# A change to a kernel

A Trainium2 kernel in raw Bass. Each change is traced through the code before it is run; then its result is given, and at the end why.

## The inputs

From the reference program:

~~~python
kernel_name = 'mk_gnn_ffn_d1_gnn_r32_ab21f8'
~~~

The reference program's inputs, by name, type and shape:

~~~text
x: float32 [3125, 256]
src: int32 [50000]
dst: int32 [50000]
L0_gnn_eps: float32 [1]
L0_gnn_W1: float32 [256, 512]
L0_gnn_b1: float32 [512]
L0_gnn_W2: float32 [512, 256]
L0_gnn_b2: float32 [256]
L0_gnn_gamma: float32 [256]
L0_gnn_beta: float32 [256]
L0_ffn_router_w: float32 [32, 256]
L0_ffn_router_b: float32 [32]
L0_ffn_W1: float32 [32, 256, 64]
L0_ffn_b1: float32 [32, 64]
L0_ffn_W2: float32 [32, 64, 256]
L0_ffn_b2: float32 [32, 256]
~~~

## The kernel

This version passes the check below. Parts that the changes do not touch are left out, as marked.

~~~python
from contextlib import ExitStack
import concourse.bass as bass
from concourse import mybir
ALU = mybir.AluOpType
ACT = mybir.ActivationFunctionType
AX = mybir.AxisListType
F32 = mybir.dt.float32
F16 = mybir.dt.float16
I32 = mybir.dt.int32
P = 128
LN_EPS = 1e-5
BN_EPS = 1e-5
# ... lines 13 to 15 left out
QUAD = 4
BPS = 2 * QUAD
STEPS = 10
GN = STEPS * BPS * W
# ... lines 20 to 23 left out
    def link(ins):
        count[0] += 1
        ins.then_inc(sem, 1)
        eng.wait_ge(sem, count[0])
# ... lines 28 to 34 left out
def gnn_moe_kernel(nc, x, src, dst, eps, gw1, gb1, gw2, gb2, gamma, beta, rw, rb, ew1, eb1, ew2, eb2, out):
    N, D = x.shape
    E = src.shape[0]
    H = gw1.shape[1]
    NE, _, EH = ew1.shape
    T = ceil_div(N, P)
# ... lines 41 to 44 left out
    GROUPS = ceil_div(N, GN)
    NP = GROUPS * GN
    BLOCKS = NP // W
    BC = ceil_div(BLOCKS, P)
    Z = T * W
    ZP = Z + 1
    CHUNKS = (N + NE * (P - 1)) // P
# ... lines 52 to 55 left out
    by_expert = nc.dram_tensor("by_expert", [CHUNKS * P, D], F32, kind="Internal").ap()
    slots_out = nc.dram_tensor("slots_out", [CHUNKS * P, D], F32, kind="Internal").ap()
    top = ExitStack()
    def sb(name, shape, dt, ctx=top):
        return ctx.enter_context(nc.sbuf_tensor(name, shape, dt))
    def psum(name, shape, dt, ctx):
        return ctx.enter_context(nc.psum_tensor(name, shape, dt))
    def sem(name, ctx):
        return ctx.enter_context(nc.semaphore(name))
    with top:
        ident = sb("ident", [P, P], F32)
        ones16 = sb("ones16", [P, P], F16)
        xt = sb("xt", [P, T, D], F32)
        xs = sb("xs", [P, T, D], F32)
# ... lines 70 to 96 left out
        dve, act_, pe_, pool_ = nc.vector, nc.scalar, nc.tensor, nc.gpsimd
# ... lines 98 to 103 left out
        def turn_row(c, turned_ps):
            for i in range(2):
                last = pe_.transpose(turned_ps[:, i, c * P:(c + 1) * P], rowsf[:, c, i, :], ident[:])
            return last
        def unpack_rows(link, c0, c1, counted=None):
# ... lines 109 to 125 left out
        BATCH = 4
        batches = [(t, min(BATCH, T - t)) for t in range(0, T, BATCH)]
        def turn_self(pe, i, selfT, self_turned, self_kept):
            t0, n = batches[i]
            if i >= 1:
                pe.wait_ge(self_kept, KD * i)
            for k in range(KD):
                for j in range(n):
                    last = pe_.transpose(selfT[:, k, j * P:(j + 1) * P], xs[:, t0 + j, k * P:(k + 1) * P], ident[:])
            last.then_inc(self_turned, 1)
        def keep_self(act, i, selfT, self_turned, self_kept):
            t0, n = batches[i]
            act.wait_ge(self_turned, i + 1)
            for k in range(KD):
                act_.activation(hT[:, k, t0 * P:(t0 + n) * P], selfT[:, k, 0:n * P], ACT.Copy,
                                scale=selfw[:]).then_inc(self_kept, 1)
        class Pass:
            def __init__(self, tag, ctx):
# ... lines 144 to 150 left out
                self.s_oh, self.s_built, self.s_at, self.s_ax, self.s_h = self.sems
            def onehots(self, vec, step, u, wait):
                if wait:
                    vec.wait_ge(self.s_built, step - 1)
                for to, n, vals in ((self.zoh, ZP, z2), (self.soh, P, slo2)):
                    dve.tensor_tensor(
# ... lines 157 to 160 left out
                        ALU.is_equal).then_inc(self.s_oh, 1)
            def add(self, vec, g):
                vec.wait_ge(self.s_ax, g + 1)
                for k in range(KD):
                    cols = hT[:, k, g * GN:(g + 1) * GN]
                    dve.scalar_tensor_tensor(out=cols, in0=self.h_ps[:, g % 2, k, 0:GN], scalar=1.0 / XSCALE,
                                             in1=cols, op0=ALU.mult, op1=ALU.add).then_inc(self.s_h, 1)
            def vector_group(self, vec, g, self_kept=None):
                self.onehots(vec, g * STEPS, 0, g > 0)
                self.onehots(vec, g * STEPS + 1, 1, g > 0)
                if g == 2 and self_kept is not None:
                    vec.wait_ge(self_kept, KD * len(batches))
                if g >= 2:
                    self.add(vec, g - 2)
                with vec.Fori(1, STEPS // 2) as i:
                    self.onehots(vec, i * 2 + g * STEPS, 0, True)
                    self.onehots(vec, i * 2 + g * STEPS + 1, 1, True)
            def build(self, pe, step, u, wait):
                pe.wait_ge(self.s_oh, 2 * step + 2)
                if wait:
                    pe.wait_ge(self.s_at, 2 * step - 2)
                for b in range(BPS):
                    last = pe_.matmul(self.build_ps[:, u, b // QUAD, (b % QUAD) * ZP:(b % QUAD + 1) * ZP],
                                      self.soh[:, u, b, :], self.zoh[:, u, b, :], start=True, stop=True)
                last.then_inc(self.s_built, 1)
            def sums(self, g, t, start, stop):
                for k in range(KD):
                    for part in range(2):
                        last = pe_.matmul(
                            self.h_ps[:, g % 2, k, 0:GN],
                            xhl[:, bass.ds(t, 1), part, k * P:(k + 1) * P].rearrange("p a b -> p (a b)"),
# ... lines 192 to 198 stand in the diff
                    if g >= 1:
                        if u == 0:
                            if first:
                                pe.wait_ge(self.s_at, 2 * STEPS * g)
                            if first and g >= 3:
                                pe.wait_ge(self.s_h, KD * (g - 2))
                            if g == 1 and split_ready is not None:
# ... lines 206 to 211 stand in the diff
                self.pair(pe, g, 0, True, False, split_ready)
                with pe.Fori(1, STEPS // 2 - 1) as i:
                    self.pair(pe, g, i, False, False, split_ready)
                self.pair(pe, g, STEPS // 2 - 1, False, True, split_ready)
            def keep(self, act, g, i, u):
                act.wait_ge(self.s_built, g * STEPS + 2 * i + u + 1)
                for q in range(2):
                    to = self.at[:, g % 2, :, bass.ds((2 * i + u) * BPS * W + q * QUAD * W, QUAD * W)]
                    fr = self.build_ps[:, u, q, 0:QUAD * ZP].rearrange("p (b z) -> p b z", z=ZP)[:, :, 0:Z]
                    act_.activation(to.rearrange("p t (b r) -> p b t r", r=W),
                                    fr.rearrange("p b (t r) -> p b t r", r=W), ACT.Copy).then_inc(self.s_at, 1)
            def scalar_group(self, act, g):
                if g >= 2:
                    act.wait_ge(self.s_ax, g - 1)
                with act.Fori(0, STEPS // 2) as i:
                    self.keep(act, g, i, 0)
                    self.keep(act, g, i, 1)
        with ExitStack() as ctx:
            headi = sb("headi", [EPART, 1], I32, ctx)
# ... lines 231 to 247 left out
            one = Pass("", ctx)
# ... lines 249 to 267 left out
            s_turnedk = sem("turned_rows_kept", ctx)
# ... lines 269 to 275 left out
            s_xs = sem("xs_ready", ctx)
            s_hi = sem("hi_ready", ctx)
            s_lo = sem("lo_ready", ctx)
            s_selfw = sem("self_weight_ready", ctx)
            s_selfT = sem("self_turned", ctx)
            s_self = sem("self_kept", ctx)
# ... lines 282 to 284 left out
            def _(sp):
# ... lines 286 to 294 left out
                sp.dma_start(xt[0:LAST, T - 1, :], x[(T - 1) * P:N, :]).then_inc(s_x[XG - 1], 16)
                sp.dma_start(epsT[:], eps.rearrange("(a b) -> a b", a=1).broadcast_to([P, 1])).then_inc(s_eps, 16)
# ... lines 297 to 306 left out
                ):
                    sp.dma_start(sbuf, dram, allow_slow_non_contiguous=True).then_inc(s_w, 16)
                sp.wait_ge(s_w, 16 * 9)
            @block.gpsimd
            def _(pool):
# ... lines 312 to 314 left out
                pool_.memset(ones16[:], 1.0).then_inc(s_const, 1)
                pool_.memset(xt[:, T - 1, :], 0.0).then_inc(s_tail, 1)
# ... lines 317 to 329 left out
                pool_.memset(ones32[:], 1.0).then_inc(s_late, 1)
# ... lines 331 to 333 left out
                for i in range(XG):
                    pool.wait_ge(s_hi, i + 1)
                    t, n = i * XT, XT
                    pool_.tensor_tensor(xhl[:, t:t + n, 1, :], xs[:, t:t + n, :], xhl[:, t:t + n, 0, :],
                                        ALU.subtract).then_inc(s_lo, 1)
            @block.tensor
            def _(pe):
                pe.wait_ge(s_hb, 1)
                pe.wait_ge(s_const, 3)
                for c in range(BC):
                    last = pe_.matmul(counts_ps[:, c:c + 1], heads_below[:, c * P:(c + 1) * P],
                                      ones16[0:EPART, 0:1], start=True, stop=True)
                last.then_inc(s_hc, 1)
                pe.wait_ge(s_late, 3)
                for c in range(BC):
# ... lines 349 to 360 stand in the diff
                pe.wait_ge(s_found, 1)
                pe.wait_ge(one.s_at, 2 * STEPS * GROUPS)
                pe_.matmul(one.build_ps[0:1, 0, 0, 0:1], foundp[:], ones32[:], start=True, stop=True)\
                   .then_inc(s_sum, 1)
                one.tensor_group(pe, GROUPS)
            @block.scalar
            def _(act):
                def keep_row(c):
# ... lines 369 to 371 left out
                    s = slice(c * P, (c + 1) * P)
                    act_.activation(dstT[:, s], turned_ps[:, 0, s], ACT.Copy).then_inc(s_turnedk, 1)
                    act_.activation(srcT[:, s], turned_ps[:, 1, s], ACT.Copy).then_inc(s_turnedk, 1)
# ... lines 375 to 377 left out
                for g in range(XG):
                    if g + 1 < BC:
                        keep_row(g + 1)
                    act.wait_ge(s_xs, (g + 1) * XT)
                    act_.activation(xhl[:, g * XT:(g + 1) * XT, 0, :], xs[:, g * XT:(g + 1) * XT, :],
# ... lines 383 to 391 stand in the diff
                link = chained(vec, s_dve)
                def group_stats(g):
                    vec.wait_ge(s_x[g], 16 if g < XG - 1 else 32)
                    for t in range(g * XT, (g + 1) * XT):
                        dve.bn_stats(stats[:, t, :], xt[:, t, :]).then_inc(s_stats, 1)
# ... lines 397 to 399 left out
                dve.tensor_scalar(heads_below[:], thr[0:EPART, :], head[:], None, ALU.is_gt).then_inc(s_hb, 1)
                vec.wait_ge(s_hc, 1)
                link(dve.tensor_scalar(line[:], counts_ps[:, 0:BC], -1.0, 0.0, ALU.add, ALU.max))
                dve.tensor_copy(linei[:], line[:]).then_inc(s_line, 1)
                group_stats(0)
                for c in range(BC):
                    vec.wait_ge(s_lines[c], 16)
                    dve.tensor_scalar(junk[:, c, :], lines[:, c, :], thrc[:, c:c + 1], 0.0, ALU.is_lt, ALU.add,
                                      accum_out=below[:, c:c + 1]).then_inc(s_cnt, 1)
                    vec.wait_ge(s_cnt, c + 1)
                    link(dve.scalar_tensor_tensor(out=start[:, c:c + 1], in0=line[:, c:c + 1], scalar=float(EK),
                                                  in1=below[:, c:c + 1], op0=ALU.mult, op1=ALU.add))
# ... lines 412 to 416 left out
                for t in range(T):
                    last = dve.bn_aggr(mv[:, t, :], stats[:, t, :])
                link(last)
                dve.tensor_scalar(var[:], mv[:, :, 1], LN_EPS, None, ALU.add).then_inc(s_var, 1)
                vec.wait_ge(s_eps, 16)
                dve.tensor_scalar(selfw[:], epsT[:], 1.0, 1.0 / XSCALE, ALU.add, ALU.mult).then_inc(s_selfw, 1)
# ... lines 423 to 425 left out
                def layernorm(a, b):
                    for t in range(a, b):
                        dve.tensor_scalar(xs[:, t, :], xt[:, t, :], mv[:, t, 0:1], rstd[:, t:t + 1],
                                          ALU.subtract, ALU.mult).then_inc(s_xs, 1)
                layernorm(0, T)
                vec.wait_ge(s_turnedk, 2)
# ... lines 432 to 435 left out
                vec.wait_ge(s_turnedk, 2 * ahead)
                unpack_rows(link, 1, ahead)
                one.vector_group(vec, 1, s_self)
                vec.wait_ge(s_turnedk, 2 * BC)
                unpack_rows(link, ahead, BC)
                dve.tensor_reduce(foundp[:], found[:], AX.X, ALU.add).then_inc(s_found, 1)
# ... lines 442 to 444 left out
                dve.tensor_copy(total[:], one.build_ps[0:1, 0, 0, 0:1]).then_inc(s_totalled, 1)
# ... lines 446 to 452 left out
        with nc.If(everything != E):
            nc.all_engine_barrier()
            with ExitStack() as ctx:
                selfT = psum("selfT_again", [P, KD, 512], F32, ctx)
                s_selfT = sem("self_turned_again", ctx)
                s_self = sem("self_kept_again", ctx)
# ... lines 459 to 477 left out
            with nc.Fori(0, ceil_div(E, P)) as i:
                with ExitStack() as ctx:
# ... lines 480 to 483 left out
                    with nc.Block() as block:
# ... lines 485 to 490 left out
                        def _(pe):
                            pe.wait_ge(s_rowsf, 1)
                            for c in range(BC):
                                last = turn_row(c, turned_ps)
# ... lines 495 to 535 left out
        with ExitStack() as ctx:
# ... lines 537 to 571 left out
            def _(pe):
                def up(g, wait):
                    for m in range(KH):
                        if wait:
                            pe.wait_ge(s_relu, (g - 1) * KH + m + 1)
                        for k in range(KD):
                            last = pe_.matmul(up_ps[:, m, 0:GN], w1[:, k, m * P:(m + 1) * P],
                                              hT[:, k, bass.ds(g * GN, GN)], start=(k == 0), stop=(k == KD - 1))
                        last.then_inc(s_up, 1)
                def down(g, u, wait):
                    if wait:
                        pe.wait_ge(s_kept, (g - 1) * KD)
                    for f in range(KD):
                        for m in range(KH):
                            if f == 0:
                                pe.wait_ge(s_relu, g * KH + m + 1)
                            last = pe_.matmul(down_ps[:, u, f, 0:GN], w2[:, m, f * P:(f + 1) * P],
# ... lines 589 to 618 left out
            def _(vec):
                def keep(g, u, n):
                    for f in range(KD):
                        vec.wait_ge(s_down, g * KD + f + 1)
                        dve.tensor_scalar(hT[:, f, bass.ds(g * GN, GN)], down_ps[:, u, f, 0:GN], b2[:, f:f + 1],
                                          None, ALU.add).then_inc(s_kept, 1)
                    for f in range(KD):
                        vec.wait_ge(s_kept, g * KD + f + 1)
                        dve.bn_stats(bstats[:, f, bass.ds(g, 1), :].rearrange("p a b -> p (a b)"),
                                     hT[:, f, bass.ds(g * GN, n)]).then_inc(s_stat, 1)
# ... lines 629 to 633 left out
        onehot = sb("onehot", [P, T, NE], F16)
        row = sb("row", [P, T], I32)
        expert = sb("expert", [1, CHUNKS], I32)
        LB = 5
        NB = T // LB
        BN_ = LB * P
        HB = BN_ // 2
        with ExitStack() as ctx:
# ... lines 642 to 651 left out
            rstd2 = sb("rstd2", [P, T], F32, ctx)
            tmp2 = sb("tmp2", [P, T], F32, ctx)
            xT = sb("xT", [P, 2, KD, BN_], F32, ctx)
# ... lines 655 to 693 stand in the diff
            s_rootB = sem("bn_root", ctx)
            s_scale = sem("bn_scale", ctx)
# ... lines 696 to 709 left out
            s_oh = sem("onehot_ready", ctx)
            s_bef = sem("before_ready", ctx)
            s_rank = sem("ranks_done", ctx)
            s_new = sem("new_pages_known", ctx)
# ... lines 714 to 719 stand in the diff
            block = ctx.enter_context(nc.Block())
# ... lines 721 to 727 stand in the diff
                    pool_.iota(to, pattern, base=base, channel_multiplier=mult,
                               allow_small_or_imprecise_dtypes=True).then_inc(s_c, 1)
                pool_.affine_select(out=valid[:], in_=ones16[:, 0:NE], compare_op=ALU.is_gt, fill=0.0, base=LAST,
                                    pattern=[[0, NE]], channel_multiplier=-1).then_inc(s_c, 1)
                pool_.affine_select(out=upper[:], in_=ones16[:], compare_op=ALU.is_gt, fill=0.0, base=0,
# ... lines 733 to 742 stand in the diff
                    pool.wait_ge(s_oh, b + 1)
                    for t in range(b * LB, (b + 1) * LB):
                        pool.wait_ge(s_bef, t + 1)
                        pool_.tensor_tensor(before[:, t + 1, :], before[:, t, :], onehot[:, t, :],
                                            ALU.add).then_inc(s_bef, 1)
                def dispatch(b):
                    pool.wait_ge(s_row, b + 1)
                    for t in range(b * LB, (b + 1) * LB):
                        n = P if t < T - 1 else LAST
                        pool_.indirect_dma_start(
                            by_expert, bass.IndirectOffsetOnAxis(ap=row[0:n, t:t + 1], axis=0),
# ... lines 754 to 760 stand in the diff
                def turn_y(b):
                    pe.wait_ge(s_bn, KD * (b + 1))
                    for t in range(b * LB, (b + 1) * LB):
                        if t >= 2:
                            pe.wait_ge(s_x1, t - 1)
                        for k in range(KD):
                            last = pe_.transpose(y_ps[:, t % 2, k * P:(k + 1) * P], hT[:, k, t * P:(t + 1) * P],
                                                 ident[:])
                        last.then_inc(s_yT, 1)
                def turn_x(b):
                    for t in range(b * LB, (b + 1) * LB):
                        pe.wait_ge(s_xn, t + 1)
                        if t >= 2:
                            pe.wait_ge(s_xTk, t - 1)
                        for k in range(KD):
                            last = pe_.transpose(x_ps[:, t % 2, k * P:(k + 1) * P], xs[:, t, k * P:(k + 1) * P],
                                                 ident[:])
                        last.then_inc(s_xT, 1)
                def logits(b):
# ... lines 780 to 782 left out
                    for i in range(2):
                        for k in range(KD):
                            last = pe_.matmul(l_ps[:, i, 0:HB], rwT[:, k, :], xT[:, b % 2, k, i * HB:(i + 1) * HB],
                                              start=(k == 0), stop=(k == KD - 1))
                    last.then_inc(s_l, 1)
                def turn_logits(b):
                    pe.wait_ge(s_lk, b + 1)
                    if b >= 1:
                        pe.wait_ge(s_oh, b)
                    for j in range(LB):
                        last = pe_.transpose(lt_ps[:, j * NE:(j + 1) * NE], lT[:, b % 2, j * P:(j + 1) * P],
                                             ident[0:NE, 0:NE])
                    last.then_inc(s_lT, 1)
                def rank(b):
                    pe.wait_ge(s_bef, (b + 1) * LB + 1)
# ... lines 798 to 837 stand in the diff
                act_.activation(rootB[:], varB[:], ACT.Sqrt).then_inc(s_rootB, 1)
                act.wait_ge(s_scale, 1)
                def apply_bn(b):
                    for k in range(KD):
                        cols = hT[:, k, b * BN_:(b + 1) * BN_]
# ... lines 843 to 848 left out
                def normalise(b):
                    act.wait_ge(s_r2, b + 1)
                    for t in range(b * LB, (b + 1) * LB):
                        act_.activation(xs[:, t, :], xt[:, t, :], ACT.Identity, bias=nmr2[:, t:t + 1],
# ... lines 853 to 861 left out
                def keep_logits(b):
                    act.wait_ge(s_l, b + 1)
                    if b >= 2:
                        act.wait_ge(s_lT, b - 1)
                    act_.activation(lT[:, b % 2, :].rearrange("p (i n) -> p i n", i=2), l_ps[:, :, 0:HB],
                                    ACT.Identity, bias=rbT[:]).then_inc(s_lk, 1)
# ... lines 868 to 871 left out
                normalise(0)
                for b in range(NB):
# ... lines 874 to 881 stand in the diff
            def _(vec):
                link = chained(vec, s_dve)
                for k in range(KD):
                    last = dve.bn_aggr(mvB[:, k, :], bstats[:, k, :, :].rearrange("p g s -> p (g s)"))
                link(last)
                dve.tensor_scalar(varB[:], mvB[:, :, 1], BN_EPS, None, ALU.add).then_inc(s_varB, 1)
                vec.wait_ge(s_rootB, 1)
                rsqrt(link, dve, scaleB[:], rootB[:], varB[:], tmpB[:])
                link(dve.tensor_tensor(scaleB[:], scaleB[:], gam[:], ALU.mult))
                link(dve.tensor_tensor(tmpB[:], mvB[:, :, 0], scaleB[:], ALU.mult))
                dve.tensor_tensor(shiftB[:], bet[:], tmpB[:], ALU.subtract).then_inc(s_scale, 1)
                def residual(b):
                    for t in range(b * LB, (b + 1) * LB):
                        vec.wait_ge(s_yT, t + 1)
                        dve.tensor_tensor(xt[:, t, :], xt[:, t, :], y_ps[:, t % 2, 0:D], ALU.add)\
                           .then_inc(s_x1, 1)
                        if t > b * LB:
                            vec.wait_ge(s_x1, t)
                            dve.bn_stats(st2[:, t - 1, :], xt[:, t - 1, :]).then_inc(s_st2, 1)
                    t = (b + 1) * LB - 1
                    vec.wait_ge(s_x1, t + 1)
                    dve.bn_stats(st2[:, t, :], xt[:, t, :]).then_inc(s_st2, 1)
# ... lines 904 to 907 left out
                    ts = slice(b * LB, (b + 1) * LB)
                    dve.tensor_scalar(var2[:, ts], mv2[:, ts, 1], LN_EPS, None, ALU.add).then_inc(s_var2, 1)
                def rstd_of(b):
                    ts = slice(b * LB, (b + 1) * LB)
                    vec.wait_ge(s_root2, b + 1)
                    rsqrt(link, dve, rstd2[:, ts], root2[:, ts], var2[:, ts], tmp2[:, ts])
                    dve.scalar_tensor_tensor(out=nmr2[:, ts], in0=mv2[:, ts, 0], scalar=-1.0, in1=rstd2[:, ts],
                                             op0=ALU.mult, op1=ALU.mult).then_inc(s_r2, 1)
# ... lines 916 to 997 stand in the diff
        SLOTS = 2 * HALF
        WS = 4
        RC = CHUNKS // SLOTS
        assert CHUNKS % SLOTS == 0
        page_bound = [((b + 1) * BN_ + NE * (P - 1)) // P for b in range(NB)]
        with ExitStack() as ctx:
# ... lines 1004 to 1016 left out
            s_u = sem("expert_up", ctx)
            s_uk = sem("expert_relu", ctx)
# ... lines 1019 to 1027 stand in the diff
                halves = ceil_div(page_bound[b], HALF)
                pool.wait_ge(s_st[0], 16 * ceil_div(halves, 2))
                pool.wait_ge(s_st[1], 16 * (halves // 2))
                for t in range(b * LB, (b + 1) * LB):
                    n = P if t < T - 1 else LAST
# ... lines 1033 to 1052 stand in the diff
                    return dram.rearrange("(q p) d -> p q d", p=P)[:, bass.ds(r * SLOTS + h * HALF, HALF), :]
                def load(r, h, later):
                    if later:
                        sp.wait_ge(s_t, r * SLOTS + (h + 1) * HALF - SLOTS)
                    sp.dma_start(xg[:, h * HALF:(h + 1) * HALF, :], pages_of(by_expert, r, h))\
                      .then_inc(s_in[h], 16)
                def store(r, h):
                    sp.wait_ge(s_dk, r * SLOTS + (h + 1) * HALF)
                    sp.dma_start(pages_of(slots_out, r, h), og[:, h * HALF:(h + 1) * HALF, :])\
# ... lines 1062 to 1064 left out
                with sp.Fori(0, RC - 1) as r:
                    load(r + 1, 0, True)
                    store(r, 0)
                    load(r + 1, 1, True)
# ... lines 1069 to 1079 stand in the diff
                    if i % HALF == 0:
                        pe.wait_ge(s_in[i // HALF], (c - i) * (16 // SLOTS) + 16)
                    if later or i >= 2:
                        pe.wait_ge(s_tk, c - 1)
                    for k in range(KD):
                        last = pe_.transpose(t_ps[:, i % 2, k * P:(k + 1) * P],
                                             xg[:, i, :].rearrange("p (d k) -> p k d", k=KD)[:, k, :], ident[:])
                    last.then_inc(s_t, 1)
                def up(c, i, later):
# ... lines 1089 to 1092 left out
                    for k in range(KD):
                        last = pe_.matmul(u_ps[0:EH, i % 2, 0:P], wc[:, i % WS, k * EH:(k + 1) * EH],
                                          xgT[:, i % 2, k, :], start=(k == 0), stop=(k == KD - 1))
                    last.then_inc(s_u, 1)
                def down(c, i, later):
# ... lines 1098 to 1144 left out
            def _(vec):
# ... lines 1146 to 1154 left out
                def keep(c, i, later):
                    vec.wait_ge(s_d, c + 1)
                    if later and i % HALF == 0:
                        vec.wait_ge(s_st[i // HALF], (c - i) * (16 // SLOTS))
                    dve.tensor_scalar(og[:, i, :], d_ps[:, i % 2, 0:D], 0.0, None, ALU.max).then_inc(s_dk, 1)
                for i in range(SLOTS):
# ... lines 1161 to 1163 left out
                    if i >= 2:
                        keep(i - 2, i - 2, False)
                with vec.Fori(1, RC) as r:
                    c = r * SLOTS
                    for i in range(SLOTS):
                        if i % WS == 0:
                            es_ = experts_of(r * (SLOTS // WS) + i // WS)
                        fetch(es_[i % WS], c + i, i, True)
# ... lines 1172 to 1180 stand in the diff
def kernel(**inputs):
    import numpy as _np
    import concourse.bacc as _bacc
# ... lines 1184 to 1195 left out
~~~

## The check

Each version is built for the chip and then run in the instruction-level simulator with its race detector on. The run must end, and the outputs must be finite and agree with the reference within bounds. A version can fail by a data race, a semaphore race, a deadlock, NaN or inf, wrong values, a read of memory that it has not written, or a refusal by the build. The simulator fills memory that was never written with NaN and refuses most reads of bytes that still belong to an earlier tile.

## Change 1, to the kernel above

~~~diff
--- before.py
+++ after.py
@@ -192,7 +192,7 @@
                             self.at[:, g % 2, bass.ds(t, 1), :].rearrange("p a b -> p (a b)"),
                             start=start and part == 0, stop=stop and part == 1, skip_group_check=True)
                 return last
-            def pair(self, pe, g, i, first, final, split_ready=None):
+            def pair(self, pe, g, i, first, final, split_ready=None, between=None):
                 for u in range(2):
                     if g < GROUPS:
                         self.build(pe, g * STEPS + 2 * i + u, u, not (g == 0 and first))
@@ -206,6 +206,8 @@
                                 pe.wait_ge(split_ready, i + 1)
                         for j in range(3 * u, 3 + 2 * u):
                             last = self.sums(g - 1, i * TPP + j, first and j == 0, final and j == TPP - 1)
+                    if between is not None:
+                        between(2 * i + u)
                 if g >= 1 and final:
                     last.then_inc(self.s_ax, 1)
             def tensor_group(self, pe, g, split_ready=None):
@@ -349,12 +351,12 @@
                     pe.wait_ge(s_rowsf, c + 1)
                     turn_row(c, turned_ps).then_inc(s_turned, 1)
                 one.tensor_group(pe, 0)
-                for i, (t, n) in enumerate(batches):
-                    pe.wait_ge(s_xs, t + n)
-                    if i == 0:
-                        pe.wait_ge(s_turnedk, 2 * BC)
-                    turn_self(pe, i, selfT, s_selfT, s_self)
-                one.tensor_group(pe, 1, s_lo)
+                pe.wait_ge(s_turnedk, 2 * BC)
+                def between(step):
+                    if step < len(batches):
+                        turn_self(pe, step, selfT, s_selfT, s_self)
+                for i in range(STEPS // 2):
+                    one.pair(pe, 1, i, i == 0, i == STEPS // 2 - 1, s_lo, between)
                 pe.wait_ge(s_self, KD * len(batches))
                 for g in range(2, GROUPS):
                     one.tensor_group(pe, g)
@@ -383,9 +385,11 @@
                                     ACT.Copy).then_inc(s_hi, 1)
                 one.scalar_group(act, 0)
                 act.wait_ge(s_selfw, 1)
-                for i in range(len(batches)):
-                    keep_self(act, i, selfT, s_selfT, s_self)
-                for g in range(1, GROUPS):
+                for step in range(STEPS):
+                    one.keep(act, 1, step // 2, step % 2)
+                    if step < len(batches):
+                        keep_self(act, step, selfT, s_selfT, s_self)
+                for g in range(2, GROUPS):
                     one.scalar_group(act, g)
             @block.vector
             def _(vec):
@@ -655,39 +659,42 @@
             lT = sb("lT", [NE, 2, BN_], F32, ctx)
             lmax = sb("lmax", [P, LB], F32, ctx)
             is_max = sb("is_max", [P, LB, NE], F32, ctx)
-            first = sb("first", [P, T], F32, ctx)
-            iota32 = sb("iota32", [P, NE], F32, ctx)
+            lfirst = sb("lfirst", [P, LB], F32, ctx)
+            down32 = sb("down32", [P, NE], F32, ctx)
             valid = sb("valid", [P, NE], F16, ctx)
             upper = sb("upper", [P, P], F16, ctx)
             before = sb("before", [P, T + 1, NE], F16, ctx)
-            ranked = sb("ranked", [P, LB, NE], F32, ctx)
-            beyond = sb("beyond", [P, LB, NE], F32, ctx)
+            picked = sb("picked", [P, 3, LB, NE], F32, ctx)
+            per_token = sb("per_token", [P, 3, LB], F32, ctx)
+            beyond = sb("beyond", [P, LB], F32, ctx)
             nmr2 = sb("nmr2", [P, T], F32, ctx)
             page_id = sb("page_id", [NE, CHUNKS], F32, ctx)
-            owned = sb("owned", [NE, 2, CHUNKS], F32, ctx)
+            first_new = sb("first_new", [NE, NB], F32, ctx)
+            new_end = sb("new_end", [NE, NB], F32, ctx)
+            from_first = sb("from_first", [NE, NB, CHUNKS], F32, ctx)
+            to_end = sb("to_end", [NE, NB, CHUNKS], F32, ctx)
+            owned = sb("owned", [NE, CHUNKS], F32, ctx)
             eid = sb("eid", [NE, 1], F32, ctx)
-            ci = sb("ci", [NE, 1], I32, ctx)
+            full_at = sb("full_at", [NE, T + 1], F32, ctx)
+            full = sb("full", [NE, T + 1], F32, ctx)
             pages = sb("pages", [NE, NB + 1], F32, ctx)
             new = sb("new", [NE, NB], F32, ctx)
-            new_end = sb("new_end", [NE, NB], F32, ctx)
             new_shift = sb("new_shift", [NE, NB], F32, ctx)
             moved = sb("moved", [NE, NB], F32, ctx)
             shifts = sb("shifts", [NE, NB + 1, 3], F32, ctx)
-            shift_diag = sb("shift_diag", [NE, 3, NE], F32, ctx)
-            shift_all = sb("shift_all", [P, 3 * NE], F32, ctx)
-            rowf = sb("rowf", [P, LB], F32, ctx)
+            shift_diag = sb("shift_diag", [NE, 3, NE], F16, ctx)
             upper32 = sb("upper32", [NE, NE], F32, ctx)
-            ones_e = sb("ones_e", [NE, P], F32, ctx)
+            ones_e = sb("ones_e", [NE, NE], F32, ctx)
+            page_e = sb("page_e", [NE, P], F16, ctx)
             y_ps = psum("y_ps", [P, 2, 512], F32, ctx)
             x_ps = psum("x_ps", [P, 2, 512], F32, ctx)
             l_ps = psum("l_ps", [NE, 2, 512], F32, ctx)
             lt_ps = psum("lt_ps", [P, 512], F32, ctx)
             m_ps = psum("m_ps", [P, 512], F32, ctx)
-            rank_ps = m_ps[:, 0:LB * NE]
-            shift_ps = m_ps[:, 256:256 + 3 * NE]
-            count_ps = m_ps[0:NE, 384:385]
-            page_ps = m_ps[0:NE, 388:389]
-            expert_ps = m_ps[0:1, 392:392 + CHUNKS]
+            pick_ps = m_ps[:, 0:3 * LB * NE].rearrange("p (a t e) -> p a t e", a=3, e=NE)
+            count_ps = lt_ps[0:NE, 256:257]
+            page_ps = lt_ps[0:NE, 260:261]
+            expert_ps = m_ps[0:1, 0:CHUNKS]
             s_c = sem("router_constants", ctx)
             s_dve = sem("bn_chain", ctx)
             s_varB = sem("bn_var", ctx)
@@ -714,6 +721,7 @@
             s_first = sem("first_new_page_done", ctx)
             s_shift = sem("shifts_ready", ctx)
             s_shiftb = sem("shifts_broadcast", ctx)
+            s_owned = sem("owned_ready", ctx)
             s_exp = sem("experts_done", ctx)
             s_row = sem("rows_ready", ctx)
             s_disp = sem("dispatched", ctx)
@@ -721,7 +729,8 @@
             @block.gpsimd
             def _(pool):
                 for to, pattern, base, mult in (
-                    (iota32[:], [[1, NE]], 0, 0),
+                    (down32[:], [[-1, NE]], NE, 0),
+                    (full_at[:], [[P, T + 1]], 0, 0),
                     (page_id[:], [[1, CHUNKS]], 0, 0),
                     (eid[:], [[0, 1]], 0, 1),
                 ):
@@ -733,10 +742,10 @@
                                     pattern=[[1, P]], channel_multiplier=-1).then_inc(s_c, 1)
                 pool_.memset(ones_e[:], 1.0).then_inc(s_c, 1)
                 pool_.memset(pages[:, 0:1], 0.0).then_inc(s_c, 1)
-                pool_.memset(shifts[:, 0, 1:2], 0.0).then_inc(s_c, 1)
-                pool_.memset(owned[:, 0, :], 0.0).then_inc(s_c, 1)
-                pool.wait_ge(s_c, 9)
-                pool_.affine_select(out=upper32[:], in_=ones_e[:, 0:NE], compare_op=ALU.is_gt, fill=0.0,
+                pool_.memset(shifts[:, 0, 0:1], 0.0).then_inc(s_c, 1)
+                pool_.memset(page_e[:], float(P)).then_inc(s_c, 1)
+                pool.wait_ge(s_c, 10)
+                pool_.affine_select(out=upper32[:], in_=ones_e[:], compare_op=ALU.is_gt, fill=0.0,
                                     base=0, pattern=[[1, NE]], channel_multiplier=-1).then_inc(s_c, 1)
                 pool_.memset(before[:, 0, :], 0.0).then_inc(s_bef, 1)
                 def count(b):
@@ -754,7 +763,9 @@
                             xs[0:n, t, :], None).then_inc(s_disp, 16)
                 for b in range(NB):
                     count(b)
-                    dispatch(b)
+                    if b >= 1:
+                        dispatch(b - 1)
+                dispatch(NB - 1)
                 pool.wait_ge(s_disp, 16 * T)
             @block.tensor
             def _(pe):
@@ -798,40 +809,44 @@
                     if b >= 1:
                         pe.wait_ge(s_row, b)
                     ts = slice(b * LB, (b + 1) * LB)
-                    pe_.matmul(rank_ps, upper[:], onehot[:, ts, :].rearrange("p t e -> p (t e)"), start=True,
-                               stop=False)
-                    pe_.matmul(rank_ps, ones16[:], before[:, ts, :].rearrange("p t e -> p (t e)"), start=False,
-                               stop=True)
-                    pe_.matmul(count_ps, before[:, (b + 1) * LB, :], ones16[:, 0:1], start=True, stop=True)\
-                       .then_inc(s_rank, 1)
+                    r = pick_ps[:, 0]
+                    pe_.matmul(r, upper[:], onehot[:, ts, :], start=True, stop=False, skip_group_check=True)
+                    pe_.matmul(r, ones16[:], before[:, ts, :], start=False, stop=False, skip_group_check=True)
+                    pe_.matmul(count_ps, before[:, (b + 1) * LB, :], ones16[:, 0:1], start=True, stop=True,
+                               skip_group_check=True).then_inc(s_rank, 1)
                 def first_new_page(b):
                     pe.wait_ge(s_new, b + 1)
-                    pe_.matmul(page_ps, ones_e[:, 0:NE], pages[:, b:b + 1], start=True, stop=False)
-                    pe_.matmul(page_ps, upper32[:], new[:, b:b + 1], start=False, stop=True).then_inc(s_first, 1)
+                    pe_.matmul(page_ps, ones_e[:], pages[:, b:b + 1], start=True, stop=False, skip_group_check=True)
+                    pe_.matmul(page_ps, upper32[:], new[:, b:b + 1], start=False, stop=True,
+                               skip_group_check=True).then_inc(s_first, 1)
                 def broadcast_shifts(b):
                     pe.wait_ge(s_shift, b + 1)
-                    pe_.matmul(shift_ps, ones_e[:], shift_diag[:].rearrange("e a f -> e (a f)"), start=True,
-                               stop=True).then_inc(s_shiftb, 1)
-                pe.wait_ge(s_c, 10)
+                    for i in range(3):
+                        last = pe_.matmul(pick_ps[:, i], page_e[:],
+                                          shift_diag[:, i, :].unsqueeze(1).broadcast_to([NE, LB, NE]),
+                                          start=(i > 0), stop=True, skip_group_check=True)
+                    last.then_inc(s_shiftb, 1)
+                pe.wait_ge(s_c, 11)
                 turn_y(0)
                 turn_y(1)
                 for b in range(NB):
-                    turn_x(b)
                     if b >= 1:
                         rank(b - 1)
+                    turn_x(b)
                     logits(b)
                     if b >= 1:
                         first_new_page(b - 1)
+                        broadcast_shifts(b - 1)
                     turn_logits(b)
-                    if b >= 1:
-                        broadcast_shifts(b - 1)
                     if b + 2 < NB:
                         turn_y(b + 2)
                 rank(NB - 1)
                 first_new_page(NB - 1)
                 broadcast_shifts(NB - 1)
                 pe.wait_ge(s_row, NB)
-                pe_.matmul(expert_ps, eid[:], owned[:, 0, :], start=True, stop=True).then_inc(s_exp, 1)
+                pe.wait_ge(s_owned, 1)
+                pe_.matmul(expert_ps, eid[:], owned[:], start=True, stop=True, skip_group_check=True)\
+                   .then_inc(s_exp, 1)
             @block.scalar
             def _(act):
                 act.wait_ge(s_varB, 1)
@@ -874,8 +889,9 @@
                     keep_x(b)
                     if b + 1 < NB:
                         root(b + 1)
+                    keep_logits(b)
+                    if b + 1 < NB:
                         normalise(b + 1)
-                    keep_logits(b)
                     if b + 3 < NB:
                         apply_bn(b + 3)
             @block.vector
@@ -916,82 +932,76 @@
                 def choose(b):
                     vec.wait_ge(s_lT, b + 1)
                     lg = lt_ps[:, 0:LB * NE].rearrange("p (t e) -> p t e", e=NE)
-                    iota = iota32[:].unsqueeze(1).broadcast_to([P, LB, NE])
-                    fs = first[:, b * LB:(b + 1) * LB]
+                    down = down32[:].unsqueeze(1).broadcast_to([P, LB, NE])
                     link(dve.tensor_reduce(lmax[:], lg, AX.X, ALU.max))
                     link(dve.tensor_tensor(is_max[:], lg, lmax[:].unsqueeze(2).broadcast_to([P, LB, NE]),
                                            ALU.is_ge))
-                    link(dve.scalar_tensor_tensor(out=is_max[:], in0=is_max[:], scalar=-float(NE), in1=iota,
-                                                  op0=ALU.mult, op1=ALU.add))
-                    link(dve.tensor_reduce(fs, is_max[:], AX.X, ALU.min))
-                    link(dve.tensor_scalar(fs, fs, float(NE), None, ALU.add))
-                    oh = onehot[:, b * LB:(b + 1) * LB, :]
+                    link(dve.tensor_tensor(is_max[:], is_max[:], down, ALU.mult))
+                    link(dve.tensor_reduce(lfirst[:], is_max[:], AX.X, ALU.max))
+                    hits = dve.tensor_tensor(onehot[:, b * LB:(b + 1) * LB, :], down,
+                                             lfirst[:].unsqueeze(2).broadcast_to([P, LB, NE]), ALU.is_equal)
                     if b < NB - 1:
-                        dve.tensor_tensor(oh, iota, fs.unsqueeze(2).broadcast_to([P, LB, NE]),
-                                          ALU.is_equal).then_inc(s_oh, 1)
+                        hits.then_inc(s_oh, 1)
                     else:
-                        link(dve.tensor_tensor(oh, iota, fs.unsqueeze(2).broadcast_to([P, LB, NE]),
-                                               ALU.is_equal))
+                        link(hits)
                         dve.tensor_tensor(onehot[:, T - 1, :], onehot[:, T - 1, :], valid[:],
                                           ALU.mult).then_inc(s_oh, 1)
                 def new_pages(b):
                     vec.wait_ge(s_rank, b + 1)
-                    link(dve.tensor_scalar(ci[:], count_ps, float(P - 1), None, ALU.add))
-                    link(dve.tensor_scalar(ci[:], ci[:], P.bit_length() - 1, None, ALU.arith_shift_right))
-                    link(dve.tensor_copy(pages[:, b + 1:b + 2], ci[:]))
+                    link(dve.tensor_scalar(full[:], full_at[:], count_ps, 0.0, ALU.is_lt, ALU.add,
+                                           accum_out=pages[:, b + 1:b + 2]))
                     dve.tensor_tensor(new[:, b:b + 1], pages[:, b + 1:b + 2], pages[:, b:b + 1],
                                       ALU.subtract).then_inc(s_new, 1)
                 def shifts_of(b):
                     vec.wait_ge(s_first, b + 1)
-                    had, got = pages[:, b:b + 1], new[:, b:b + 1]
-                    link(dve.tensor_scalar(shifts[:, b, 0:1], had, float(P), None, ALU.mult))
-                    link(dve.tensor_scalar(new_shift[:, b:b + 1], page_ps, had, float(P), ALU.subtract, ALU.mult))
-                    link(dve.tensor_tensor(shifts[:, b, 2:3], new_shift[:, b:b + 1], shifts[:, b, 1:2],
-                                           ALU.subtract))
-                    if b >= 1:
-                        vec.wait_ge(s_shiftb, b)
-                    link(dve.tensor_tensor(shift_diag[:], ident[0:NE, 0:NE].unsqueeze(1).broadcast_to([NE, 3, NE]),
-                                           shifts[:, b, :].unsqueeze(2).broadcast_to([NE, 3, NE]), ALU.mult))
-                    link(dve.tensor_tensor(new_end[:, b:b + 1], page_ps, got, ALU.add))
-                    link(dve.scalar_tensor_tensor(out=owned[:, 1, :], in0=page_id[:], scalar=new_end[:, b:b + 1],
-                                                  in1=owned[:, 0, :], op0=ALU.is_ge, op1=ALU.subtract))
-                    link(dve.scalar_tensor_tensor(out=owned[:, 0, :], in0=page_id[:], scalar=page_ps,
-                                                  in1=owned[:, 1, :], op0=ALU.is_ge, op1=ALU.subtract))
-                    link(dve.scalar_tensor_tensor(out=moved[:, b:b + 1], in0=got, scalar=0.0,
-                                                  in1=shifts[:, b, 2:3], op0=ALU.is_gt, op1=ALU.mult))
-                    dve.tensor_tensor(shifts[:, b + 1, 1:2], shifts[:, b, 1:2], moved[:, b:b + 1],
-                                      ALU.add).then_inc(s_shift, 1)
-                    vec.wait_ge(s_shift, b + 1)
+                    old, limit, change = (shifts[:, b, i:i + 1] for i in range(3))
+                    link(dve.tensor_tensor(new_shift[:, b:b + 1], page_ps, pages[:, b:b + 1], ALU.subtract))
+                    link(dve.tensor_tensor(limit, old, pages[:, b:b + 1], ALU.add))
+                    link(dve.tensor_tensor(change, new_shift[:, b:b + 1], old, ALU.subtract))
+                    dve.tensor_tensor(shift_diag[:], ident[0:NE, 0:NE].unsqueeze(1).broadcast_to([NE, 3, NE]),
+                                      shifts[:, b, :].unsqueeze(2).broadcast_to([NE, 3, NE]), ALU.mult)\
+                       .then_inc(s_shift, 1)
+                    link(dve.scalar_tensor_tensor(out=moved[:, b:b + 1], in0=new[:, b:b + 1], scalar=0.0,
+                                                  in1=change, op0=ALU.is_gt, op1=ALU.mult))
+                    link(dve.tensor_tensor(shifts[:, b + 1, 0:1], old, moved[:, b:b + 1], ALU.add))
                 def place(b):
                     vec.wait_ge(s_shiftb, b + 1)
                     ts = slice(b * LB, (b + 1) * LB)
-                    rank = rank_ps.rearrange("p (t e) -> p t e", e=NE)
-                    def shift(i):
-                        return shift_all[:, i * NE:(i + 1) * NE].unsqueeze(1).broadcast_to([P, LB, NE])
-                    link(dve.tensor_copy(shift_all[:], shift_ps))
-                    link(dve.tensor_tensor(ranked[:], rank, shift(1), ALU.add))
-                    link(dve.tensor_tensor(beyond[:], rank, shift(0), ALU.is_ge))
-                    link(dve.tensor_tensor(beyond[:], beyond[:], shift(2), ALU.mult))
-                    link(dve.tensor_tensor(ranked[:], ranked[:], beyond[:], ALU.add))
-                    link(dve.tensor_tensor(ranked[:], ranked[:], onehot[:, ts, :], ALU.mult))
-                    link(dve.tensor_reduce(rowf[:], ranked[:], AX.X, ALU.add))
-                    dve.tensor_copy(row[:, ts], rowf[:]).then_inc(s_row, 1)
-                vec.wait_ge(s_c, 10)
+                    link(dve.tensor_tensor(picked[:], pick_ps, onehot[:, ts, :].unsqueeze(1)
+                                           .broadcast_to([P, 3, LB, NE]), ALU.mult))
+                    link(dve.tensor_reduce(per_token[:], picked[:], AX.X, ALU.add))
+                    shifted, limit, change = (per_token[:, i, :] for i in range(3))
+                    link(dve.tensor_tensor(beyond[:], shifted, limit, ALU.is_ge))
+                    link(dve.tensor_tensor(beyond[:], beyond[:], change, ALU.mult))
+                    dve.tensor_tensor(row[:, ts], shifted, beyond[:], ALU.add).then_inc(s_row, 1)
+                vec.wait_ge(s_c, 11)
                 residual(0)
                 rstd_of(0)
                 for b in range(NB):
                     if b + 1 < NB:
                         residual(b + 1)
+                    if b >= 1:
+                        new_pages(b - 1)
+                    if b + 1 < NB:
                         rstd_of(b + 1)
                     if b >= 1:
-                        new_pages(b - 1)
+                        shifts_of(b - 1)
                     choose(b)
                     if b >= 1:
-                        shifts_of(b - 1)
                         place(b - 1)
                 new_pages(NB - 1)
                 shifts_of(NB - 1)
                 place(NB - 1)
+                link(dve.tensor_tensor(first_new[:], new_shift[:], pages[:, 0:NB], ALU.add))
+                link(dve.tensor_tensor(new_end[:], first_new[:], new[:], ALU.add))
+                page = page_id[:].unsqueeze(1).broadcast_to([NE, NB, CHUNKS])
+                link(dve.tensor_tensor(from_first[:], page, first_new[:].unsqueeze(2)
+                                       .broadcast_to([NE, NB, CHUNKS]), ALU.is_ge))
+                link(dve.tensor_tensor(to_end[:], page, new_end[:].unsqueeze(2).broadcast_to([NE, NB, CHUNKS]),
+                                       ALU.is_lt))
+                link(dve.tensor_tensor(from_first[:], from_first[:], to_end[:], ALU.mult))
+                dve.tensor_reduce(owned[:], from_first[:].rearrange("e b q -> e q b"), AX.X, ALU.add)\
+                   .then_inc(s_owned, 1)
                 vec.wait_ge(s_exp, 1)
                 dve.tensor_copy(expert[:], expert_ps)
         HALF = 4
@@ -1019,9 +1029,9 @@
             s_d = sem("expert_down", ctx)
             s_dk = sem("expert_kept", ctx)
             s_one = sem("ones_row", ctx)
-            s_taken = [sem(f"tokens_taken{b}", ctx) for b in range(NB)]
+            s_taken = [sem(f"tokens_taken{b}", ctx) for b in range(NB - 1)]
+            s_last = [sem(f"last_tokens_taken{j}", ctx) for j in range(LB)]
             s_add = sem("added", ctx)
-            s_o_pool = sem("stored_early", ctx)
             s_o = sem("stored", ctx)
             block = ctx.enter_context(nc.Block())
             def take_batch(pool, b):
@@ -1033,20 +1043,16 @@
                     pool_.indirect_dma_start(
                         xs[0:n, t, :], None, slots_out[0:min(halves * HALF, CHUNKS) * P, :],
                         bass.IndirectOffsetOnAxis(ap=row[0:n, t:t + 1], axis=0)
-                    ).then_inc(s_taken[b], 16)
+                    ).then_inc(s_taken[b] if b < NB - 1 else s_last[t - b * LB], 16)
             @block.gpsimd
             def _(pool):
                 pool_.memset(hg[EH:EH + 1], 1.0).then_inc(s_one, 1)
                 for b in range(NB):
                     take_batch(pool, b)
-                    if b < NB - 1:
-                        ts = slice(b * LB, (b + 1) * LB)
-                        pool.wait_ge(s_taken[b], 16 * LB)
-                        pool_.tensor_tensor(xt[:, ts, :], xt[:, ts, :], xs[:, ts, :], ALU.add).then_inc(s_add, 1)
-                        pool.wait_ge(s_add, b + 1)
-                        pool.dma_start(out[b * BN_:(b + 1) * BN_, :].rearrange("(t p) d -> p t d", p=P),
-                                       xt[:, ts, :]).then_inc(s_o_pool, 16)
-                pool.wait_ge(s_o_pool, 16 * (NB - 1))
+                for b in range(NB - 1):
+                    pool.wait_ge(s_taken[b], 16 * LB)
+                for s in s_last:
+                    pool.wait_ge(s, 16)
             @block.sync
             def _(sp):
                 def pages_of(dram, r, h):
@@ -1069,11 +1075,15 @@
                     store(r, 1)
                 store(RC - 1, 0)
                 store(RC - 1, 1)
+                for b in range(NB - 1):
+                    sp.wait_ge(s_add, b + 1)
+                    sp.dma_start(out[b * BN_:(b + 1) * BN_, :].rearrange("(t p) d -> p t d", p=P),
+                                 xt[:, b * LB:(b + 1) * LB, :]).then_inc(s_o, 16)
                 for t in range(T - LB, T):
                     n = P if t < T - 1 else LAST
                     sp.wait_ge(s_add, t - (T - LB) + NB)
                     sp.dma_start(out[t * P:t * P + n, :], xt[0:n, t, :]).then_inc(s_o, 16)
-                sp.wait_ge(s_o, 16 * LB)
+                sp.wait_ge(s_o, 16 * (NB - 1 + LB))
             @block.tensor
             def _(pe):
                 def turn(c, i, later):
@@ -1172,9 +1182,13 @@
                         keep(c + i - 2, (i - 2) % SLOTS, i >= 2)
                 keep(CHUNKS - 2, SLOTS - 2, True)
                 keep(CHUNKS - 1, SLOTS - 1, True)
-                vec.wait_ge(s_taken[NB - 1], 16 * LB)
+                for b in range(NB - 1):
+                    vec.wait_ge(s_taken[b], 16 * LB)
+                    ts = slice(b * LB, (b + 1) * LB)
+                    dve.tensor_tensor(xt[:, ts, :], xt[:, ts, :], xs[:, ts, :], ALU.add).then_inc(s_add, 1)
                 for t in range(T - LB, T):
                     n = P if t < T - 1 else LAST
+                    vec.wait_ge(s_last[t - (T - LB)], 16)
                     dve.tensor_tensor(xt[0:n, t, :], xt[0:n, t, :], xs[0:n, t, :], ALU.add).then_inc(s_add, 1)
 _INS = ["x", "src", "dst", "L0_gnn_eps", "L0_gnn_W1", "L0_gnn_b1", "L0_gnn_W2", "L0_gnn_b2", "L0_gnn_gamma",
         "L0_gnn_beta", "L0_ffn_router_w", "L0_ffn_router_b", "L0_ffn_W1", "L0_ffn_b1", "L0_ffn_W2", "L0_ffn_b2"]
~~~

### Trace

1. The hunks, in diff order.
- `pair` gains `between`, called after each half-step.
- The PE in group 1 runs five Python-level `one.pair(pe, 1, ...)` calls with `turn_self` inside. Its `s_xs` waits go, and `s_turnedk` and `s_self` stay.
- ACT interleaves `one.keep(act, 1, ...)` with `keep_self`.
- Router buffers change: `down32`, `full_at`, `picked`, `per_token`, `page_e`, an F16 `shift_diag`, `from_first`, `to_end`. `count_ps`/`page_ps` move to the `lt_ps` bank, and `pick_ps` and `expert_ps` use `m_ps`.
- `s_owned` is new, and the `s_c` totals become 10 and 11.
- Pool dispatches one batch late. PE, ACT and DVE loop orders change.
- `choose`, `new_pages`, `shifts_of`, `place` and `owned` are rewritten.
- Last block: `s_taken` shrinks to NB-1, `s_last` is new, the adds move from Pool to DVE, the stores move to SP.

2. `turn_self` reads `xs` without `s_xs`. Is `xs` ready? The bounds `range(3 * u, 3 + 2 * u)` give five tiles per pair. Step 1 reads tiles 4 to 7, and if XT is 5, `s_lo >= 1` covers only tiles 0 to 4, so that wait alone is not enough. But `build` for step 10 first waits `s_oh >= 22`. Those one-hots come from `vector_group(vec, 1, ...)`, behind `layernorm(0, T)` on DVE's strict FIFO, so all T tiles are complete. Closed by `pe.wait_ge(self.s_oh, 2 * step + 2)`.

3. Group 1 handshake, ACT and PE.
- PE builds 10, waiting `s_at >= 18` (group 0 leaves 20). It does sums with `s_at >= 20` and `s_lo >= 1`, then self 0.
- ACT `keep` waits `s_built >= 11` and brings `s_at` to 22. `keep_self(0)` waits `s_selfT >= 1`.
- PE build 11 needs 20; self 1 needs `s_self >= KD`, already given; build 12 needs `s_at >= 22`, which comes before `keep_self(0)`.
- Middle: self 3 needs 3*KD from `keep_self(2)`, which follows `keep` of step 12. Last: for T = 25 self 6 is the final one, and steps 7 to 9 only build and keep.
- `last.then_inc(self.s_ax, 1)` still names the last sum, since `between` does not rebind `last`.

No cycle.

4. Could `selfT` overlap the bank being accumulated? Its definition is left out. Group 1 accumulates in `h_ps[:, 0]`. The unchanged wait for all of `s_self` stands before group 2, the first to write `h_ps[:, 1]`; nothing printed puts `selfT` in half 0. `turned_ps` is guarded by the `2 * BC` wait, now ahead of the first pair. `hT` is added to only after DVE's `s_self` wait in group 2.

5. Constants: four iotas, two selects, and the memsets of `ones_e`, `pages`, `shifts`, `page_e` make 10; `upper32` is the 11th. PE and DVE wait 11. `shifts[:, 0, 0:1]` is written, and limit and change are written before `shift_diag` reads all three.

6. `lt_ps` bank sharing. Can PE write `count_ps` while DVE reads logits?
- `rank(b-1)` waits `s_bef >= b*LB+1`. Pool reaches that only after `s_oh >= b`, so `choose(b-1)` has finished with `lt_ps`.
- DVE reads the count after `s_rank`; PE's next write to that bank, `first_new_page(b-1)`, waits `s_new >= b`, after the linked count read.
- DVE reads `page_ps` in the first linked operation of `shifts_of`. PE's next write there is `turn_logits(b)`, behind `broadcast_shifts(b-1)` and its `s_shift >= b`.
- The tail `rank(NB-1)` needs `s_oh = NB`.

Each two-engine use of the bank is ordered.

7. Written bits in `m_ps`. `rank` starts region 0, then adds the second product. Count and page starts now clear only `lt_ps`, so region 0's bits survive. `broadcast_shifts` at i=0 uses `start=False` and adds; i=1 and i=2 use `start=True`, which per the Trainium skill's PSUM page clears bits over the bank but not data. Region 0 keeps its sum. The next `rank(b)` waits `s_row >= b`, after `place(b-1)` read the bank. `expert_ps` waits `s_row = NB` and `s_owned`.

8. Shift arithmetic. `page_e` holds 128 and `shift_diag` small page counts, exact in F16; the product is 128*shift per expert on every partition. Shifted = rank + 128*old, limit = 128*(old + had). `shifted >= limit` means rank >= 128*had, then 128*(new - old) is added. With had=2, old=3, new shift 7: rank 250 gives 634 < 640 and stays; rank 256 gives 640 and becomes 1152 = 256 + 896. Correct. Invalid tokens give 0.

9. Pages: the sum over t of `128*t < count` gives 0 for 0, 1 for 128, 2 for 129, equal to the old rounded shift. The form with `accum_out` matches the `below` line; a PSUM pointer scalar was used before as `page_ps`. `choose`: `down` is NE-e, so the maximum of masked `down` is the first maximal expert. `owned` is one over [page_ps, page_ps+new), since `new_shift + pages` restores `page_ps`; unowned pages give 0 as a finite id.

10. `shift_diag` lost its explicit `s_shiftb` wait. The write in `shifts_of(b)` comes after `place(b-1)`, which waits `s_shiftb >= b`. Closed. `onehot` read in `place` is reached through `s_rank`, itself behind `s_bef` and `s_oh`.

11. Operand shapes. `picked` has free dims 3, LB, NE; the one-hot broadcast is a zero step over a contiguous run, with one PSUM input. The moving operand of the shift matmul repeats through a zero step, which is a read. Three regions need 15*NE columns in 512, so NE up to 34. NE is 32, by `NE, _, EH = ew1.shape` and the listed `L0_ffn_W1`, so the regions fit; the old slices allowed up to 42. The SBUF total cannot be formed, and growth is a few KiB at most.

12. Router deadlock, middle trip b.
- PE `rank(b-1)` needs `s_row >= b-1` from DVE's previous trip and `count(b-1)`, which precedes `dispatch(b-2)`. `turn_x(b)` needs `normalise(b)` from ACT's previous trip.
- DVE: `residual(b+1)`, `new_pages(b-1)` after that rank, `rstd_of(b+1)` after ACT `root(b+1)`, which follows `keep_x(b)`; then shifts.
- PE broadcast, then `turn_logits(b)` after `keep_logits(b)`, which no longer stands behind `normalise(b+1)`. `choose(b)` then `place(b-1)`.
- Pool `count(b)` then `dispatch(b-1)`.

First trip has no b-1 work; the tail runs in the same order with `dispatch(NB-1)` last. No cycle.

13. Last block. Each `s_taken[b]` is awaited at 16*LB, all its DMAs; each `s_last[j]` receives one DMA and is awaited at 16. `s_add` goes 1..NB-1 for batches, then NB.. for tiles, matching `t - (T - LB) + NB`. SP issues its page stores before waiting on `s_add`, so gathers can finish. `s_o` totals 16*(NB-1+LB). The Pool wait removed from before the adds is replaced by DVE's `vec.wait_ge(s_taken[b], 16 * LB)`, and those on `s_add` and `s_o_pool` by SP's waits on `s_add` and `s_o`.

14. Weighing. No fault was found in the printed lines. The riskiest new access is the delayed accumulation onto region 0 of `m_ps` together with count and page in the logits bank; the count and page starts clear only `lt_ps`, and the `s_bef`, `s_new` and `s_shift` waits order the uses of that bank. Residual doubt lies in the unseen `selfT` definition. The forecast is a pass.

Verdict before the run: it passes the check (chance of passing: 86 in 100).

### Result

The version passed the check.

## Why change 1 passed

A near version failed with a data race:

~~~text
RaceCondition: Single-core race (core 0)
WRITE(by_expert) without proper synchronization with prior op WRITE(by_expert) that updates dispatched to 16, but this WRITE only waited on dispatched >= 0. Both are SDMA packets (numbered per (queue, engine) ring, over the whole run, in the order their producers registered them): prior is packet #15 on SWDGE queue 0 (qPoolDynamic) engine 3; current is packet #16 on SWDGE queue 0 (qPoolDynamic) engine 0: different SDMA engines of one queue, and nothing but a waited semaphore orders packets across engines. Remedy: wait the earlier DMA's semaphore before issuing the later one, or keep every pack [cut]
[cut]
~~~

From that version to this one:

~~~diff
--- before.py
+++ after.py
@@ -693,6 +693,6 @@
             m_ps = psum("m_ps", [P, 512], F32, ctx)
             pick_ps = m_ps[:, 0:3 * LB * NE].rearrange("p (a t e) -> p a t e", a=3, e=NE)
-            count_ps = m_ps[0:NE, 480:481]
-            page_ps = m_ps[0:NE, 484:485]
+            count_ps = lt_ps[0:NE, 256:257]
+            page_ps = lt_ps[0:NE, 260:261]
             expert_ps = m_ps[0:1, 0:CHUNKS]
             s_c = sem("router_constants", ctx)
~~~

The weakest place is the rank sum held in region 0 of `m_ps`. `rank` leaves it there, and `broadcast_shifts` later adds a shift onto it with `start=(i > 0)`, so at i=0 nothing restarts it. Between the two, the count and page matmuls each use `start=True`. By the Trainium skill's PSUM page, such a matmul clears the written bits of the whole 2 KiB bank in the quadrants it writes, and an unstarted matmul overwrites where the bit is clear. `count_ps = lt_ps[0:NE, 256:257]` and `page_ps = lt_ps[0:NE, 260:261]` send those clears to the logits bank, whose logits `choose` has already read.

The near version had `count_ps = m_ps[0:NE, 480:481]`. There the start cleared region 0's bits on the partitions of the count's quadrant, and the i=0 product replaced the rank with the bare shift. Tokens of one expert on those partitions then got equal `row` values, so indirect writes hit the same rows of `by_expert`. The message reports just that: two WRITEs of `by_expert` with only `dispatched >= 0` waited. It does not print the rows; that they come from equal `row` values is likely. The differing lines alter only the bank and columns of `count_ps` and `page_ps`, no wait on `s_disp`.

On a chip. No chip run of this version is shown, and a pass in the simulator leaves that open.

The trace in hindsight. The forecast was right. Step 7 decided it: "Count and page starts now clear only `lt_ps`, so region 0's bits survive"; the near run bears this out. Step 6 closes the price of the move, sharing the logits bank.

Step 3 is false twice. "self 1 needs `s_self >= KD`, already given": `keep_self(0)` may still be running, and the wait itself holds PE. "steps 7 to 9 only build and keep": PE also issues `sums` there, three tiles at u=0 and two at u=1. Neither harms the no-cycle result.

Step 4 rested on a left-out line (`selfT`), and step 11's SBUF growth on a guess. The pass settles the doubts on `selfT` and space for this build and simulator only.

To carry over. When a partial sum stays in PSUM for a later unstarted matmul, list every `start=True` matmul and every transpose issued in between and check that none writes the same bank and quadrant, even in other columns. A lost rank can surface as a DRAM write race on a scatter.
